# A change to a kernel

A Trainium2 kernel in Tile for eight cores. Each change is traced through the code before it is run; then its result is given, and at the end why.

## The inputs

From the reference program:

~~~python
kernel_name = 'mk_prb_d1_jaxref_r4_bb6ff9'
~~~

The reference program's inputs, by name, type and shape, before any split over the cores:

~~~text
L0_attn_x: bfloat16 [8, 512, 256]
L0_attn_Wq: bfloat16 [256, 256]
L0_attn_bq: bfloat16 [256]
L0_attn_Wk: bfloat16 [256, 256]
L0_attn_bk: bfloat16 [256]
L0_attn_Wv: bfloat16 [256, 256]
L0_attn_bv: bfloat16 [256]
L0_attn_Wo: bfloat16 [256, 256]
L0_attn_bo: bfloat16 [256]
L0_attn_Aq: bfloat16 [8, 256]
L0_attn_Bq: bfloat16 [256, 8]
L0_attn_Av: bfloat16 [8, 256]
L0_attn_Bv: bfloat16 [256, 8]
L0_ffn_router_w: bfloat16 [256, 8]
L0_ffn_router_b: bfloat16 [8]
L0_ffn_we_gate: bfloat16 [8, 256, 256]
L0_ffn_we_up: bfloat16 [8, 256, 256]
L0_ffn_we_down: bfloat16 [8, 256, 256]
~~~

## The kernel

This version passes the check below.

~~~python
import contextlib
import concourse.bass as bass
import concourse.tile as tile
from concourse import mybir
from concourse.libnrt import PhysicalAddress
from concourse.masks import make_identity
from concourse.replica_groups import get_dma_mask_from_physical
from concourse.libnrt import logical_to_physical_core_id
BF16 = mybir.dt.bfloat16
F32 = mybir.dt.float32
AF = mybir.ActivationFunctionType
OP = mybir.AluOpType
AX = mybir.AxisListType
H, D, C, T, E = 16, 16, 256, 512, 8
NQ = 4
P = 128
NB = 16
LIMIT = 256.0 * 256.0
ET = mybir.EngineType
DELAY = 4
def input_shard_spec():
    return {"L0_attn_x": (("core_a", "core_b", "hbm"), None, None)}
def kernel(tc, ins, outs):
    nc = tc.nc
    out = outs[0]
    x_d = ins["L0_attn_x"]
    G = lambda n: ins["L0_attn_" + n]
    Fm = lambda n: ins["L0_ffn_" + n]
    with (
        tc.sbuf_pool(name="const", bufs=1) as cp,
        tc.sbuf_pool(name="work", bufs=3) as wp,
        tc.sbuf_pool(name="pp", bufs=6) as ppool,
        tc.sbuf_pool(name="aa", bufs=2 * (DELAY + 2)) as ap_,
        tc.psum_pool(name="ps_s", bufs=2) as ps_s,
        tc.psum_pool(name="ps_o", bufs=1) as ps_o,
        tc.psum_pool(name="ps_g", bufs=2) as ps_g,
        tc.psum_pool(name="ps_y", bufs=1) as ps_y,
        tc.manual_schedule(),
        contextlib.ExitStack() as stack,
    ):
        warm = cp.tile([P, P], BF16, name="warm")
        nc.vector.memset(warm[:], 0.0)
        A = cp.tile([P, 2, C], BF16, name="A_qv")
        Bl = cp.tile([P, 2, 2, P], BF16, name="B_qv")
        nc.vector.memset(Bl[:], 0.0)
        nc.vector.memset(A[:], 0.0)
        eps_t = cp.tile([P, 1], F32, name="eps_t")
        nc.vector.memset(eps_t[:], 1e-5)
        ones_b = cp.tile([P, P], BF16, name="ones_b")
        nc.vector.memset(ones_b[:], 1.0)
        x_sb = cp.tile([P, NQ, C], BF16, name="x_sb")
        xr = x_d[0].rearrange("(c p) f -> p c f", p=P)
        nc.sync.dma_start(out=x_sb[:, 0:2], in_=xr[:, 0:2])
        nc.scalar.dma_start(out=x_sb[:, 2:4], in_=xr[:, 2:4])
        def loadw(name, eng):
            t = cp.tile([P, 2, C], BF16, name="w_" + name)
            eng.dma_start(out=t[:], in_=G(name).rearrange("(k p) f -> p k f", p=P))
            return t
        Wk = loadw("Wk", nc.sync)
        nc.sync.dma_start(out=Bl[:, 0, :, 0:8], in_=G("Bq").rearrange("(k p) r -> p k r", p=P))
        nc.sync.dma_start(out=Bl[:, 1, :, 0:8], in_=G("Bv").rearrange("(k p) r -> p k r", p=P))
        Wq = loadw("Wq", nc.sync)
        rw = cp.tile([P, 2, E], BF16, name="rw")
        nc.sync.dma_start(out=rw[:], in_=Fm("router_w").rearrange("(k p) e -> p k e", p=P))
        nc.scalar.dma_start(out=A[0:8, 0], in_=G("Aq")[:, :])
        nc.scalar.preload_act_table_set("sqrt_and_others")
        ident = cp.tile([P, P], BF16, name="ident")
        make_identity(nc, ident[:])
        bqk = cp.tile([P, 2, 2], BF16, name="bqk")
        nc.gpsimd.dma_start(out=bqk[:, 1], in_=G("bk").rearrange("(k p) -> p k", p=P))
        nc.gpsimd.dma_start(out=bqk[:, 0], in_=G("bq").rearrange("(k p) -> p k", p=P))
        nc.sync.dma_start(out=A[0:8, 1], in_=G("Av")[:, :])
        Wv = loadw("Wv", nc.sync)
        bvb = cp.tile([P, C], BF16, name="bvb")
        bob = cp.tile([P, C], BF16, name="bob")
        rbb = cp.tile([P, E], BF16, name="rbb")
        nc.sync.dma_start(out=bvb[:], in_=G("bv")[None, :].to_broadcast([P, C]))
        nc.sync.dma_start(out=rbb[:], in_=Fm("router_b")[None, :].to_broadcast([P, E]))
        wg = cp.tile([P, E, 2, C], BF16, name="wg")
        wu = cp.tile([P, E, 2, C], BF16, name="wu")
        wd = cp.tile([P, E, 2, C], BF16, name="wd")
        def loade(t, n, lo, hi):
            nc.sync.dma_start(out=t[:, lo:hi], in_=Fm(n)[lo:hi].rearrange("e (k p) f -> p e k f", p=P))
        loade(wg, "we_gate", 0, 2)
        loade(wu, "we_up", 0, 2)
        Wo = loadw("Wo", nc.sync)
        nc.sync.dma_start(out=bob[:], in_=G("bo")[None, :].to_broadcast([P, C]))
        loade(wg, "we_gate", 2, 4)
        loade(wu, "we_up", 2, 4)
        loade(wd, "we_down", 0, 2)
        for lo in (4, 6):
            loade(wg, "we_gate", lo, lo + 2)
            loade(wu, "we_up", lo, lo + 2)
            loade(wd, "we_down", lo - 2, lo)
        loade(wd, "we_down", 6, 8)
        pari = cp.tile([P, 8], F32, name="pari")
        nc.gpsimd.memset(pari[:], 1.0)
        nc.gpsimd.affine_select(
            out=pari[:], in_=pari[:], compare_op=OP.is_ge, fill=0.0, base=0,
            pattern=[[-16, 8]], channel_multiplier=1,
        )
        nc.gpsimd.affine_select(
            out=pari[:], in_=pari[:], compare_op=OP.is_ge, fill=0.0, base=15,
            pattern=[[16, 8]], channel_multiplier=-1,
        )
        par = cp.tile([P, 2], F32, name="par")
        for j in range(2):
            nc.gpsimd.tensor_tensor(out=par[:, j : j + 1], in0=pari[:, j : j + 1], in1=pari[:, j + 2 : j + 3], op=OP.add)
            nc.gpsimd.tensor_tensor(out=par[:, j : j + 1], in0=par[:, j : j + 1], in1=pari[:, j + 4 : j + 5], op=OP.add)
            nc.gpsimd.tensor_tensor(out=par[:, j : j + 1], in0=par[:, j : j + 1], in1=pari[:, j + 6 : j + 7], op=OP.add)
        hmask = cp.tile([P, 8], BF16, name="hmask")
        nc.gpsimd.tensor_copy(out=hmask[:], in_=pari[:])
        def keep_warm(n):
            for _ in range(n):
                nc.tensor.matmul(ob[:, 0:P], lhsT=warm[:], rhs=warm[:], start=True, stop=True)
        ob = ps_o.tile([P, 512], F32, name="ob")
        yb = ps_y.tile([P, 2, C], F32, name="yb")
        for _ in range(18):
            nc.tensor.matmul(ob[:, 0:P], lhsT=warm[:], rhs=warm[:], start=True, stop=True)
        mv = cp.tile([P, NQ, 2], F32, name="mv")
        rstd = cp.tile([P, NQ], F32, name="rstd")
        xn = cp.tile([P, NQ, C], BF16, name="xn")
        bqkf = cp.tile([P, 2, 2], F32, name="bqkf")
        bkm = cp.tile([P, 2, 2], F32, name="bkm")
        WkT = cp.tile([P, 2, C], BF16, name="WkT")
        WqT = cp.tile([P, 2, C], BF16, name="WqT")
        WvT = cp.tile([P, 2, C], BF16, name="WvT")
        WoT = cp.tile([P, 2, C], BF16, name="WoT")
        BT = cp.tile([P, 2, C], BF16, name="BT")
        xT = cp.tile([P, 2, T], BF16, name="xT")
        xnT = cp.tile([P, 2, T], BF16, name="xnT")
        def stats(cs):
            sts = []
            for c in cs:
                st = wp.tile([P, 6], F32, name="st")
                nc.vector.bn_stats(out=st[:], in_=x_sb[:, c])
                sts.append(st)
            for c, st in zip(cs, sts):
                nc.vector.bn_aggr(out=mv[:, c], in_=st[:])
        def wT(w, lora, pt):
            for kc in range(2):
                for kd in range(2):
                    o = pt[:, kc, kd * P : (kd + 1) * P]
                    nc.tensor.matmul(o, lhsT=w[:, kd, kc * P : (kc + 1) * P], rhs=ident[:], start=True, stop=lora is None)
                    if lora is not None:
                        nc.tensor.matmul(o, lhsT=A[:, lora, kc * P : (kc + 1) * P], rhs=BT[:, lora, kd * P : (kd + 1) * P], start=False, stop=True)
        def transposes(pt, src, cs):
            for i, c in enumerate(cs):
                for k in range(2):
                    nc.tensor.transpose(pt[:, k, i], src[:, c, k * P : (k + 1) * P], ident[:])
        flat = lambda t: t[:].rearrange("p k c t -> p k (c t)")
        half = lambda t, h: t[:, :, h * 2 * P : (h + 1) * 2 * P]
        def norm(eng, c):
            eng.tensor_scalar(
                out=xn[:, c], in0=x_sb[:, c], scalar1=mv[:, c, 0:1], scalar2=rstd[:, c : c + 1],
                op0=OP.subtract, op1=OP.mult,
            )
        stats((0, 1))
        stats((2, 3))
        pr0 = ps_g.tile([P, 2, 2, P], BF16, name="pr0", tag="g")
        transposes(pr0, x_sb, (0, 1))
        nc.scalar.copy(out=half(xT, 0), in_=flat(pr0))
        pr1 = ps_g.tile([P, 2, 2, P], BF16, name="pr1", tag="g")
        transposes(pr1, x_sb, (2, 3))
        nc.scalar.copy(out=half(xT, 1), in_=flat(pr1))
        hw = ps_s.tile([P, 2, C], F32, name="hw", tag="S")
        wT(Wk, None, hw)
        nc.scalar.copy(out=WkT[:], in_=hw[:])
        ptb = ps_g.tile([P, C], F32, name="ptb", tag="g")
        for k in range(2):
            nc.tensor.matmul(ptb[:, k * P : (k + 1) * P], lhsT=Bl[:, 0, k], rhs=ident[:], start=True, stop=True)
        nc.vector.tensor_scalar(out=BT[:, 0], in0=ptb[:], scalar1=4.0, scalar2=None, op0=OP.mult)
        nc.scalar.activation(out=rstd[:], in_=mv[:, :, 1], func=AF.Sqrt, bias=eps_t[:])
        nc.scalar.preload_act_table_set("exp_and_others")
        keep_warm(3)
        hw2 = ps_s.tile([P, 2, C], F32, name="hw2", tag="S")
        wT(Wq, 0, hw2)
        nc.scalar.copy(out=WqT[:], in_=hw2[:])
        pr = ps_g.tile([P, NQ + 1, E], F32, name="pr", tag="g")
        for c in range(NQ):
            for kc in range(2):
                nc.tensor.matmul(pr[:, c], lhsT=xT[:, kc, c * P : (c + 1) * P], rhs=rw[:, kc], start=kc == 0, stop=kc == 1)
        for kc in range(2):
            nc.tensor.matmul(pr[:, NQ], lhsT=ones_b[:], rhs=rw[:, kc], start=kc == 0, stop=kc == 1)
        keep_warm(2)
        nc.vector.reciprocal(out=rstd[:], in_=rstd[:])
        nc.gpsimd.tensor_copy(out=bqkf[:], in_=bqk[:])
        for j in range(2):
            nc.gpsimd.tensor_scalar(out=bkm[:, j], in0=bqkf[:, 1], scalar1=par[:, j : j + 1], scalar2=None, op0=OP.mult)
        for c in range(NQ):
            norm(nc.vector, c)
        px = ps_s.tile([P, 2, 2, P], BF16, name="px", tag="S")
        transposes(px, xn, (0, 1))
        nc.vector.tensor_copy(out=half(xnT, 0), in_=flat(px))
        px2 = ps_g.tile([P, 2, 2, P], BF16, name="px2", tag="g")
        transposes(px2, xn, (2, 3))
        keep_warm(6)
        nc.vector.tensor_copy(out=half(xnT, 1), in_=flat(px2))
        rs = cp.tile([P, NQ + 1, E], F32, name="rs")
        nc.vector.tensor_copy(out=rs[:], in_=pr[:])
        bc = lambda ap: ap.to_broadcast([P, NQ, E])
        tmp = cp.tile([P, NQ, E], F32, name="tmp")
        lg = cp.tile([P, NQ, E], F32, name="lg")
        nc.gpsimd.tensor_tensor(out=tmp[:], in0=rs[:, NQ : NQ + 1].to_broadcast([P, NQ, E]), in1=bc(mv[:, :, 0:1]), op=OP.mult)
        nc.gpsimd.tensor_tensor(out=lg[:], in0=rs[:, 0:NQ], in1=tmp[:], op=OP.subtract)
        nc.gpsimd.tensor_tensor(out=lg[:], in0=lg[:], in1=bc(rstd[:, :, None]), op=OP.mult)
        nc.gpsimd.tensor_tensor(out=lg[:], in0=lg[:], in1=rbb[:, None, :].to_broadcast([P, NQ, E]), op=OP.add)
        qT = cp.tile([P, 2, T], BF16, name="qT")
        kM = cp.tile([P, 2, 2, T], BF16, name="kM")
        def proj(o, w, g, h, sl=None):
            sl = sl or slice(h * 2 * P, (h + 1) * 2 * P)
            for kc in range(2):
                nc.tensor.matmul(o[:, sl], lhsT=w[:, kc, g * P : (g + 1) * P], rhs=xnT[:, kc, sl], start=kc == 0, stop=kc == 1)
        def k_act(o, j, g, sl=slice(0, T)):
            nc.scalar.activation(out=kM[:, j, g, sl], in_=o[:, sl], func=AF.Identity, bias=bkm[:, j, g : g + 1], scale=par[:, j : j + 1])
        def k_dve(o, j, g, sl=slice(0, T)):
            nc.vector.tensor_scalar(out=kM[:, j, g, sl], in0=o[:, sl], scalar1=bqkf[:, 1, g : g + 1], scalar2=par[:, j : j + 1], op0=OP.add, op1=OP.mult)
        def q_ev(eng, o, g, sl=slice(0, T)):
            if eng is nc.scalar:
                nc.scalar.activation(out=qT[:, g, sl], in_=o[:, sl], func=AF.Identity, bias=bqkf[:, 0, g : g + 1])
            else:
                nc.vector.tensor_scalar(out=qT[:, g, sl], in0=o[:, sl], scalar1=bqkf[:, 0, g : g + 1], scalar2=None, op0=OP.add)
        pq0 = ps_s.tile([P, P], F32, name="pq0", tag="S")
        yf = yb[:].rearrange("p a c -> p (a c)")
        proj(ob, WkT, 0, 0)
        proj(pq0, WqT, 0, 0, slice(0, P))
        proj(yf, WkT, 0, 1)
        k_act(ob, 0, 0, slice(0, 2 * P))
        k_dve(yf, 0, 0, slice(2 * P, T))
        q_ev(nc.scalar, pq0, 0, slice(0, P))
        ptiles = {}
        po_t = {}
        gu_t = {}
        a3_t = {}
        y_t = {}
        wb = cp.tile([P, NQ, E, P], BF16, name="wb")
        xb = cp.tile([P, NQ, C], F32, name="xb")
        res = cp.tile([P, NQ, C], BF16, name="res")
        def S(b):
            q, g, p = b // 4, (b % 4) // 2, b % 2
            sa = ps_s.tile([P, 2, 4, P], F32, name="sa", tag="S")
            sb = ps_s.tile([P, 2, 4, P], F32, name="sb", tag="S")
            for kc in range(4):
                for r in range(4):
                    nc.tensor.matmul(
                        (sa, sb)[r // 2][:, r % 2, kc], lhsT=kM[32 * r : 32 * r + 32, p, g, kc * P : (kc + 1) * P],
                        rhs=qT[32 * r : 32 * r + 32, g, q * P : (q + 1) * P], start=True, stop=True,
                    )
            return sa, sb
        def EXP(b, st):
            ps = []
            for s in st:
                pt = ppool.tile([P, 2, 4, P], BF16, name="pexp")
                nc.scalar.activation(out=pt[:], in_=s[:], func=AF.Exp, scale=0.25)
                ps.append(pt)
            ptiles[b] = ps
        def AV(b):
            q, g, p = b // 4, (b % 4) // 2, b % 2
            if b % 4 == 0:
                po_t[q] = ob[:, 0 : H * (D + 1)].rearrange("p (h d) -> p h d", d=D + 1)
            po = po_t[q]
            ps = ptiles.pop(b)
            for r in range(4):
                h = g * 8 + 2 * r + p
                for kc in range(4):
                    nc.tensor.matmul(po[:, h], lhsT=ps[r // 2][:, r % 2, kc], rhs=v1[:, kc, h], start=kc == 0, stop=kc == 3)
        def pair(b, only):
            return [2 * (b % 4) + i for i in range(2) if only is None or i == only]
        def GU(b, only=None):
            q = b // 4
            for e in pair(b, only):
                gu = ps_g.tile([P, 2, 2, P], F32, name="gu", tag="g")
                for a, w in ((0, wg), (1, wu)):
                    for f in range(2):
                        for kc in range(2):
                            nc.tensor.matmul(gu[:, a, f], lhsT=w[:, e, kc, f * P : (f + 1) * P], rhs=xnT[:, kc, q * P : (q + 1) * P], start=kc == 0, stop=kc == 1)
                gu_t[q, e] = gu
        th_t = {}
        def TH(b, only=None):
            q = b // 4
            for e in pair(b, only):
                th = wp.tile([P, 2, P], BF16, name="th")
                nc.scalar.activation(out=th[:], in_=gu_t[q, e][:, 0], func=AF.Tanh, scale=0.5)
                th_t[q, e] = th
        def AA(b, only=None):
            q = b // 4
            for e in pair(b, only):
                gu, th = gu_t.pop((q, e)), th_t.pop((q, e))
                a1 = wp.tile([P, 2, P], BF16, name="a1")
                nc.vector.scalar_tensor_tensor(out=a1[:], in0=th[:], scalar=1.0, in1=gu[:, 0], op0=OP.add, op1=OP.mult)
                a2 = ap_.tile([P, 2, P], BF16, name="a2")
                nc.vector.tensor_tensor(out=a2[:], in0=a1[:], in1=gu[:, 1], op=OP.mult)
                a3_t[q, e] = a2
        def EW(b, only=None):
            TH(b, only)
            AA(b, only)
        def WT(b, only=None, eng=nc.gpsimd):
            q = b // 4
            for e in pair(b, only):
                a2 = a3_t[q, e]
                a3 = ap_.tile([P, 2, P], BF16, name="a3")
                eng.tensor_tensor(out=a3[:], in0=a2[:], in1=wb[:, q, e, None, :].to_broadcast([P, 2, P]), op=OP.mult)
                a3_t[q, e] = a3
        def DN(b, only=None):
            q = b // 4
            if b % 4 == 0:
                y_t[q] = yb[:, q % 2]
            for e in pair(b, only):
                a3 = a3_t.pop((q, e))
                for f in range(2):
                    nc.tensor.matmul(y_t[q], lhsT=a3[:, f], rhs=wd[:, e, f], start=e == 0 and f == 0, stop=e == E - 1 and f == 1)
        on_t = {}
        def NORM(q):
            po = po_t[q]
            rc = wp.tile([P, H], F32, name="rc")
            nc.vector.reciprocal(out=rc[:], in_=po[:, :, D])
            on = wp.tile([P, C], BF16, name="on")
            nc.vector.tensor_tensor(
                out=on[:].rearrange("p (h d) -> p h d", d=D), in0=po[:, :, 0:D],
                in1=rc[:, :, None].to_broadcast([P, H, D]), op=OP.mult,
            )
            on_t[q] = on
        def OTR(q, ev=nc.vector.tensor_copy):
            pot = ob[:, 384:512].bitcast(BF16).rearrange("p (k t) -> p k t", k=2)
            for k in range(2):
                nc.tensor.transpose(pot[:, k], on_t[q][:, k * P : (k + 1) * P], ident[:])
            oT = wp.tile([P, 2, P], BF16, name="oT")
            ev(out=oT[:], in_=pot)
            on_t[q] = oT
        def OPROJ(q):
            oT = on_t.pop(q)
            for k in range(2):
                nc.tensor.matmul(y_t[q], lhsT=oT[:, k], rhs=WoT[:, k], start=False, stop=False)
        def RES(q):
            nc.vector.tensor_tensor(out=res[:, q], in0=y_t[q], in1=xb[:, q], op=OP.add)
        lands = [cp.tile([P, 8, C], BF16, name=f"land{q}") for q in range(NQ)]
        groups = [list(range(8))]
        cc = stack.enter_context(tc.collective(replica_groups=groups, shared_outs=[l[:] for l in lands], sems=NQ))
        def SEND(q):
            land = lands[q]
            recv = cc.sems[q]
            for arm in tc.SwitchCoreId([mybir.EngineType.Pool, mybir.EngineType.SP], n=128):
                rank = arm.logical % 8
                me = arm.pa
                root = PhysicalAddress.from_phys(
                    logical_to_physical_core_id(arm.logical - rank, arm.node_id_4), node_id=arm.node_id_4
                )
                if rank == 0:
                    if q == 0:
                        cc.wait_entry_barrier(synchronizes=[l[:] for l in lands])
                    n = sum(
                        bin(get_dma_mask_from_physical(logical_to_physical_core_id(arm.logical + r, arm.node_id_4), me.phys)).count("1")
                        for r in range(1, 8)
                    )
                    cc.wait_inc(recv, n, acquire=[land[:]])
                    nc.sync.dma_start(out=out[0, q * P : (q + 1) * P], in_=res[:, q])
                    nc.sync.dma_start(out=out[1:8, q * P : (q + 1) * P].rearrange("b p f -> p b f"), in_=land[:, 1:8])
                else:
                    cc.remote_dma(
                        land[:, rank], res[:, q], remote_sem=recv, pid=root.pnc, routing_id=root.rid,
                        dma_engine_mask=get_dma_mask_from_physical(me.phys, root.phys),
                    )
        sqq = cp.tile([P, 2, T], BF16, name="sqq")
        sqk = cp.tile([P, 2, 2, T], BF16, name="sqk")
        m1 = cp.tile([P, 2], BF16, name="m1")
        m2 = cp.tile([1, 2], F32, name="m2")
        flag = cp.tile([1, 1], mybir.dt.int32, name="flag")
        nrm = ob[:, 272:400].rearrange("p (a c g h) -> p a c g h", a=2, c=4, g=2)
        def SQK(g):
            nc.gpsimd.tensor_tensor(out=sqk[:, :, g], in0=kM[:, :, g], in1=kM[:, :, g], op=OP.mult)
        def SQQ():
            nc.vector.tensor_tensor(out=sqq[:], in0=qT[:], in1=qT[:], op=OP.mult)
        def NRMK():
            for g in range(2):
                for c in range(NQ):
                    for j in range(2):
                        nc.tensor.matmul(nrm[:, 1, c, g], lhsT=sqk[:, j, g, c * P : (c + 1) * P], rhs=hmask[:], start=j == 0, stop=j == 1)
        def NRMQ():
            for g in range(2):
                for c in range(NQ):
                    nc.tensor.matmul(nrm[:, 0, c, g], lhsT=sqq[:, g, c * P : (c + 1) * P], rhs=hmask[:], start=True, stop=True)
        def FLAG1():
            nc.vector.tensor_reduce(out=m1[:], in_=ob[:, 272:400].rearrange("p (a n) -> p a n", a=2), op=OP.max, axis=AX.X)
        mT = ob[0:1, 272:400].bitcast(BF16).rearrange("p (a n) -> p a n", a=2)
        def FLAG2():
            for j in range(2):
                nc.tensor.transpose(mT[:, j], m1[:, j : j + 1], ident[:])
        def FLAG3():
            nc.vector.tensor_reduce(out=m2[:], in_=mT, op=OP.max, axis=AX.X)
            nc.vector.tensor_scalar(out=flag[:], in0=m2[:, 0:1], scalar1=m2[:, 1:2], scalar2=LIMIT, op0=OP.mult, op1=OP.is_gt)
        def TRUE_MAX(st):
            kS = cp.tile([P, 2, T], BF16, name="tm_k")
            vS = cp.tile([P, NQ, 8, D + 1], BF16, name="tm_v")
            wS = cp.tile([P, C], BF16, name="tm_w")
            qS = cp.tile([P, P], BF16, name="tm_q")
            with tc.For_i(0, 2) as g:
                nc.vector.tensor_copy(out=kS[:], in_=kM[:, :, bass.ds(g, 1)].rearrange("p j a t -> p j (a t)"))
                nc.vector.tensor_copy(out=vS[:], in_=v1[:, :, bass.ds(g * 8, 8)])
                nc.vector.tensor_copy(out=wS[:], in_=WoT[:, bass.ds(g, 1)].rearrange("p a c -> p (a c)"))
                with tc.For_i(0, NQ) as q:
                    nc.vector.tensor_copy(out=qS[:], in_=qT[:, bass.ds(g, 1), bass.ds(q * P, P)].rearrange("p a t -> p (a t)"))
                    po = ob[:, 0 : 8 * (D + 1)].rearrange("p (h d) -> p h d", d=D + 1)
                    pot = ob[:, 136:200].bitcast(BF16)
                    tp = ob[:, 256:512].bitcast(BF16).rearrange("p (k t) -> p k t", k=NQ)
                    yo = ob[:, 256:512]
                    s_ = yb[:].rearrange("p a c -> p (a c)")
                    for h in range(8):
                        rows = slice(32 * (h // 2), 32 * (h // 2) + 32)
                        nc.tensor.matmul(s_, lhsT=qS[rows], rhs=kS[rows, h % 2], start=True, stop=True)
                        mxn = wp.tile([P, 1], F32, name="tm_m")
                        nc.vector.tensor_reduce(out=mxn[:], in_=s_, op=OP.max, axis=AX.X)
                        nc.vector.tensor_scalar(out=mxn[:], in0=mxn[:], scalar1=-0.25, scalar2=None, op0=OP.mult)
                        pe = wp.tile([P, T], BF16, name="tm_p")
                        nc.scalar.activation(out=pe[:], in_=s_, func=AF.Exp, bias=mxn[:], scale=0.25)
                        for kc in range(NQ):
                            nc.tensor.transpose(tp[:, kc], pe[:, kc * P : (kc + 1) * P], ident[:])
                        pT = wp.tile([P, NQ, P], BF16, name="tm_pT")
                        nc.vector.tensor_copy(out=pT[:], in_=tp)
                        for kc in range(NQ):
                            nc.tensor.matmul(po[:, h], lhsT=pT[:, kc], rhs=vS[:, kc, h], start=kc == 0, stop=kc == 3)
                    rc = wp.tile([P, 8], F32, name="tm_rc")
                    nc.vector.reciprocal(out=rc[:], in_=po[:, :, D])
                    on = wp.tile([P, P], BF16, name="tm_on")
                    nc.vector.tensor_tensor(
                        out=on[:].rearrange("p (h d) -> p h d", d=D), in0=po[:, :, 0:D],
                        in1=rc[:, :, None].to_broadcast([P, 8, D]), op=OP.mult,
                    )
                    nc.tensor.transpose(pot, on[:], ident[:])
                    oT = wp.tile([P, P], BF16, name="tm_oT")
                    nc.vector.tensor_copy(out=oT[:], in_=pot)
                    nc.tensor.matmul(yo, lhsT=oT[:], rhs=wS[:], start=True, stop=True)
                    xq = xb[:, bass.ds(q, 1)].rearrange("p a c -> p (a c)")
                    nc.vector.tensor_tensor(out=xq, in0=xq, in1=yo, op=OP.add)
            nc.vector.memset(qT[:], 0.0)
            nc.vector.memset(WoT[:], 0.0)
            nc.vector.memset(ob[:], 1.0)
            for pt in ptiles[3]:
                nc.vector.memset(pt[:], 1.0)
            for s4 in st:
                nc.vector.memset(s4[:], 0.0)
        st = S(0)
        EXP(0, st)
        ptb1 = ps_g.tile([P, C], F32, name="ptb1", tag="g")
        for k in range(2):
            nc.tensor.matmul(ptb1[:, k * P : (k + 1) * P], lhsT=Bl[:, 1, k], rhs=ident[:], start=True, stop=True)
        k_dve(ob, 1, 0, slice(0, 2 * P))
        k_dve(yf, 1, 0, slice(2 * P, T))
        nc.vector.tensor_scalar(out=BT[:, 1], in0=ptb1[:], scalar1=4.0, scalar2=None, op0=OP.mult)
        mx = cp.tile([P, NQ, 8], F32, name="mx")
        for c in range(NQ):
            nc.vector.max(out=mx[:, c], in_=lg[:, c])
        ex = cp.tile([P, NQ, E], F32, name="ex")
        nc.gpsimd.tensor_tensor(out=ex[:], in0=lg[:], in1=bc(mx[:, :, 0:1]), op=OP.subtract)
        nc.gpsimd.tensor_scalar(out=ex[:], in0=ex[:], scalar1=-80.0, scalar2=None, op0=OP.max)
        msk = cp.tile([P, NQ, E], F32, name="msk")
        nc.vector.tensor_tensor(out=msk[:], in0=lg[:], in1=bc(mx[:, :, 1:2]), op=OP.is_ge)
        pk1 = ob
        for h in range(2):
            proj(pk1, WkT, 1, h)
        k_dve(pk1, 0, 1)
        ptv = ps_g.tile([P, 2, C], F32, name="ptv", tag="g")
        wT(Wv, 1, ptv)
        nc.vector.tensor_copy(out=WvT[:], in_=ptv[:])
        pq1 = ps_g.tile([P, T], F32, name="pq1", tag="g")
        for h in range(2):
            proj(pq1, WqT, 1, h)
        nc.scalar.activation(out=ex[:], in_=ex[:], func=AF.Exp)
        SQK(0)
        nc.gpsimd.tensor_tensor(out=ex[:], in0=ex[:], in1=msk[:], op=OP.mult)
        v1 = cp.tile([P, NQ, H, D + 1], BF16, name="v1")
        nc.gpsimd.memset(v1[:, :, :, D : D + 1], 1.0)
        k_dve(pk1, 1, 1)
        SQK(1)
        nc.gpsimd.tensor_tensor(out=xb[:], in0=x_sb[:], in1=bob[:, None, :].to_broadcast([P, NQ, C]), op=OP.add)
        st = S(1)
        q_ev(nc.scalar, pq1, 1)
        EXP(1, st)
        def v_half(c2):
            pv = ps_g.tile([P, 2, C], F32, name="pv", tag="g")
            for i in range(2):
                c = 2 * c2 + i
                for kc in range(2):
                    nc.tensor.matmul(pv[:, i], lhsT=xnT[:, kc, c * P : (c + 1) * P], rhs=WvT[:, kc], start=kc == 0, stop=kc == 1)
            nc.vector.tensor_tensor(
                out=v1[:, 2 * c2 : 2 * c2 + 2, :, 0:D], in0=pv[:].rearrange("p i (h d) -> p i h d", d=D),
                in1=bvb[:].rearrange("p (h d) -> p h d", d=D)[:, None].to_broadcast([P, 2, H, D]), op=OP.add,
            )
        v_half(0)
        v_half(1)
        pq0b = yf
        proj(pq0b, WqT, 0, 0, slice(P, T))
        GU(0, 0)
        sm = cp.tile([P, NQ], F32, name="sm")
        nc.vector.reduce_sum(out=sm[:], in_=ex[:], axis=AX.X)
        nc.vector.reciprocal(out=sm[:], in_=sm[:])
        wr = cp.tile([P, NQ, E], BF16, name="wr")
        nc.vector.tensor_scalar(out=sm[:], in0=sm[:], scalar1=0.5, scalar2=None, op0=OP.mult)
        nc.vector.tensor_tensor(out=wr[:], in0=ex[:], in1=bc(sm[:, :, None]), op=OP.mult)
        EW(0, 0)
        st = S(2)
        EXP(2, st)
        GU(0, 1)
        AV(0)
        AV(1)
        q_ev(nc.vector, pq0b, 0, slice(P, T))
        SQQ()
        NRMK()
        prt = yf[0 : NQ * E, 0:64].bitcast(BF16)
        nc.tensor.transpose(prt, wr[:].rearrange("p c e -> p (c e)"), ident[:])
        wrT = cp.tile([NQ * E, P], BF16, name="wrT")
        nc.vector.tensor_copy(out=wrT[:], in_=prt)
        wr_d = tc.dram_tile([NQ * E, P], BF16, name="wr_d")
        nc.sync.dma_start(out=wr_d[:], in_=wrT[:])
        for lo, hi in ((0, 1), (1, 4)):
            nc.sync.dma_start(
                out=wb[:, lo:hi].rearrange("p c e t -> p (c e t)"),
                in_=wr_d[lo * E : hi * E].rearrange("j t -> (j t)")[None, :].to_broadcast([P, (hi - lo) * E * P]),
            )
        GU(1, 0)
        EW(0, 1)
        st = S(3)
        NRMQ()
        FLAG1()
        EW(1, 0)
        EXP(3, st)
        GU(1, 1)
        AV(2)
        FLAG2()
        FLAG3()
        wT(Wo, None, yb)
        GU(2, 0)
        TH(1, 1)
        nc.scalar.copy(out=WoT[:], in_=yb[:])
        for b in range(4, NB):
            st = S(b)
            if b == 4:
                unsafe = nc.values_load(flag[:], engines=[ET.PE, ET.Activation, ET.DVE, ET.Pool, ET.SP], min_val=0, max_val=1)
                with tc.If(unsafe > 0, preferred_fallthrough_block=False):
                    TRUE_MAX(st)
                AA(1, 1)
                EW(2, 0)
            EXP(b, st)
            AV(b - 1)
            if b % 4 == 0:
                NORM(b // 4 - 1)
            if b >= DELAY + 1:
                d = b - DELAY - 1
                if d % 4 == 0:
                    OTR(d // 4)
                DN(d)
                if d % 4 == 1:
                    OPROJ(d // 4)
                if d % 4 == 3:
                    RES(d // 4)
            WT(b - 4)
            if b > DELAY + 1 and (b - DELAY - 1) % 4 == 0:
                SEND((b - DELAY - 1) // 4 - 1)
            GU(b - 2, 1)
            GU(b - 1, 0)
            EW(b - 2, 1)
            EW(b - 1, 0)
        GU(NB - 2, 1)
        AV(NB - 1)
        DN(NB - 5)
        WT(NB - 4)
        RES(2)
        GU(NB - 1, 0)
        EW(NB - 2, 1)
        DN(NB - 4)
        WT(NB - 3)
        NORM(3)
        GU(NB - 1, 1)
        EW(NB - 1, 0)
        OTR(3, nc.scalar.copy)
        DN(NB - 3)
        OPROJ(3)
        WT(NB - 2)
        EW(NB - 1, 1)
        WT(NB - 1, 0, nc.vector)
        WT(NB - 1, 1, nc.vector)
        SEND(2)
        DN(NB - 2)
        DN(NB - 1)
        RES(3)
        SEND(3)
~~~

## The check

Each version is built for the chip and then run in the instruction-level simulator with its race detector on. The run must end, and the outputs must be finite and agree with the reference within bounds. A version can fail by a data race, a semaphore race, a deadlock, NaN or inf, wrong values, a read of memory that it has not written, or a refusal by the build. The simulator fills memory that was never written with NaN and refuses most reads of bytes that still belong to an earlier tile. Tile gives a tile its slot at its first write; tiles of one tag take their slots in the order in which the code first writes them, while other ready work may be reordered; a deadlock over slots is found when the kernel is built.

## Change 1, to the kernel above

~~~diff
--- before.py
+++ after.py
@@ -17,7 +17,8 @@
 NB = 16
 LIMIT = 256.0 * 256.0
 ET = mybir.EngineType
-DELAY = 4
+CAP = 64
+LAG = 2
 def input_shard_spec():
     return {"L0_attn_x": (("core_a", "core_b", "hbm"), None, None)}
 def kernel(tc, ins, outs):
@@ -30,7 +31,7 @@
         tc.sbuf_pool(name="const", bufs=1) as cp,
         tc.sbuf_pool(name="work", bufs=3) as wp,
         tc.sbuf_pool(name="pp", bufs=6) as ppool,
-        tc.sbuf_pool(name="aa", bufs=2 * (DELAY + 2)) as ap_,
+        tc.sbuf_pool(name="aa", bufs=4) as ap_,
         tc.psum_pool(name="ps_s", bufs=2) as ps_s,
         tc.psum_pool(name="ps_o", bufs=1) as ps_o,
         tc.psum_pool(name="ps_g", bufs=2) as ps_g,
@@ -110,6 +111,19 @@
             nc.gpsimd.tensor_tensor(out=par[:, j : j + 1], in0=par[:, j : j + 1], in1=pari[:, j + 6 : j + 7], op=OP.add)
         hmask = cp.tile([P, 8], BF16, name="hmask")
         nc.gpsimd.tensor_copy(out=hmask[:], in_=pari[:])
+        tri = cp.tile([P, P], BF16, name="tri")
+        nc.gpsimd.memset(tri[:], 1.0)
+        nc.gpsimd.affine_select(
+            out=tri[:], in_=tri[:], compare_op=OP.is_ge, fill=0.0, base=0, pattern=[[1, P]], channel_multiplier=-1
+        )
+        iota_f = cp.tile([P, CAP], BF16, name="iota_f")
+        nc.gpsimd.iota(out=iota_f[:], pattern=[[1, CAP]], base=1, channel_multiplier=0, allow_small_or_imprecise_dtypes=True)
+        iota_p = cp.tile([P, 1], F32, name="iota_p")
+        for h in range(2):
+            nc.gpsimd.iota(
+                out=iota_p[h * CAP : (h + 1) * CAP], pattern=[[0, 1]], base=1, channel_multiplier=1,
+                allow_small_or_imprecise_dtypes=True,
+            )
         def keep_warm(n):
             for _ in range(n):
                 nc.tensor.matmul(ob[:, 0:P], lhsT=warm[:], rhs=warm[:], start=True, stop=True)
@@ -231,9 +245,10 @@
         ptiles = {}
         po_t = {}
         gu_t = {}
-        a3_t = {}
         y_t = {}
-        wb = cp.tile([P, NQ, E, P], BF16, name="wb")
+        pw = cp.tile([P, 2, NQ, 2, 4], BF16, name="pw")
+        wbp = cp.tile([P, NQ, 2, 4, P], BF16, name="wbp")
+        onehot = cp.tile([P, NQ, 4, 2, CAP], BF16, name="onehot")
         xb = cp.tile([P, NQ, C], F32, name="xb")
         res = cp.tile([P, NQ, C], BF16, name="res")
         def S(b):
@@ -264,51 +279,72 @@
                 h = g * 8 + 2 * r + p
                 for kc in range(4):
                     nc.tensor.matmul(po[:, h], lhsT=ps[r // 2][:, r % 2, kc], rhs=v1[:, kc, h], start=kc == 0, stop=kc == 3)
-        def pair(b, only):
-            return [2 * (b % 4) + i for i in range(2) if only is None or i == only]
-        def GU(b, only=None):
-            q = b // 4
-            for e in pair(b, only):
-                gu = ps_g.tile([P, 2, 2, P], F32, name="gu", tag="g")
-                for a, w in ((0, wg), (1, wu)):
+        def ONEHOT(eng, q, lo=0, hi=4):
+            k = hi - lo
+            eng.tensor_tensor(
+                out=onehot[:, q, lo:hi], in0=iota_f[:, None, None, :].to_broadcast([P, k, 2, CAP]),
+                in1=pw[:, :, q, 1, lo:hi].rearrange("p h j -> p j h")[:, :, :, None].to_broadcast([P, k, 2, CAP]), op=OP.is_equal,
+            )
+        xg_t, th_t, a2_t, pd_t, ds_t, ow_t = {}, {}, {}, {}, {}, {}
+        gd_t = {}
+        def gd(b):
+            if b not in gd_t:
+                gd_t[b] = ps_g.tile([P, 2, C], F32, name="gd", tag="g")
+            return gd_t[b]
+        def GA(n, b):
+            q, j = n // 4, n % 4
+            pg = gd(b)[:, 0].rearrange("p (k s) -> p k s", k=2)
+            for k in range(2):
+                nc.tensor.matmul(
+                    pg[:, k], lhsT=xn[:, q, k * P : (k + 1) * P], rhs=onehot[:, q, j].rearrange("p h s -> p (h s)"), start=True, stop=True
+                )
+            xg = ap_.tile([P, 2, P], BF16, name="xg")
+            nc.vector.tensor_copy(out=xg[:], in_=pg)
+            xg_t[n] = xg
+        def GU(n):
+            gu = ps_g.tile([P, 2, 2, 2, CAP], F32, name="gu", tag="g")
+            xg = xg_t.pop(n)
+            for a, w in ((0, wg), (1, wu)):
+                for h in range(2):
                     for f in range(2):
                         for kc in range(2):
-                            nc.tensor.matmul(gu[:, a, f], lhsT=w[:, e, kc, f * P : (f + 1) * P], rhs=xnT[:, kc, q * P : (q + 1) * P], start=kc == 0, stop=kc == 1)
-                gu_t[q, e] = gu
-        th_t = {}
-        def TH(b, only=None):
-            q = b // 4
-            for e in pair(b, only):
-                th = wp.tile([P, 2, P], BF16, name="th")
-                nc.scalar.activation(out=th[:], in_=gu_t[q, e][:, 0], func=AF.Tanh, scale=0.5)
-                th_t[q, e] = th
-        def AA(b, only=None):
-            q = b // 4
-            for e in pair(b, only):
-                gu, th = gu_t.pop((q, e)), th_t.pop((q, e))
-                a1 = wp.tile([P, 2, P], BF16, name="a1")
-                nc.vector.scalar_tensor_tensor(out=a1[:], in0=th[:], scalar=1.0, in1=gu[:, 0], op0=OP.add, op1=OP.mult)
-                a2 = ap_.tile([P, 2, P], BF16, name="a2")
-                nc.vector.tensor_tensor(out=a2[:], in0=a1[:], in1=gu[:, 1], op=OP.mult)
-                a3_t[q, e] = a2
-        def EW(b, only=None):
-            TH(b, only)
-            AA(b, only)
-        def WT(b, only=None, eng=nc.gpsimd):
-            q = b // 4
-            for e in pair(b, only):
-                a2 = a3_t[q, e]
-                a3 = ap_.tile([P, 2, P], BF16, name="a3")
-                eng.tensor_tensor(out=a3[:], in0=a2[:], in1=wb[:, q, e, None, :].to_broadcast([P, 2, P]), op=OP.mult)
-                a3_t[q, e] = a3
-        def DN(b, only=None):
-            q = b // 4
-            if b % 4 == 0:
+                            nc.tensor.matmul(
+                                gu[:, a, h, f], lhsT=w[:, 2 * (n % 4) + h, kc, f * P : (f + 1) * P],
+                                rhs=xg[:, kc, h * CAP : (h + 1) * CAP], start=kc == 0, stop=kc == 1,
+                            )
+            gu_t[n] = gu
+        def TH(n):
+            th = ap_.tile([P, 2, 2, CAP], BF16, name="th")
+            nc.scalar.activation(out=th[:], in_=gu_t[n][:, 0], func=AF.Tanh, scale=0.5)
+            th_t[n] = th
+        def AA(n):
+            gu, th = gu_t.pop(n), th_t.pop(n)
+            a1 = ap_.tile([P, 2, 2, CAP], BF16, name="a1")
+            nc.vector.scalar_tensor_tensor(out=a1[:], in0=th[:], scalar=1.0, in1=gu[:, 0], op0=OP.add, op1=OP.mult)
+            a2 = ap_.tile([P, 2, 2, CAP], BF16, name="a2")
+            nc.vector.tensor_tensor(out=a2[:], in0=a1[:], in1=gu[:, 1], op=OP.mult)
+            a2_t[n] = a2
+        def DD(n, b, ev=nc.vector.tensor_copy):
+            pd = gd(b)[:, 1]
+            a2 = a2_t.pop(n)
+            for f in range(2):
+                for h in range(2):
+                    nc.tensor.matmul(pd[h * CAP : (h + 1) * CAP], lhsT=a2[:, h, f], rhs=wd[:, 2 * (n % 4) + h, f], start=f == 0, stop=f == 1)
+            ds = ap_.tile([P, C], BF16, name="ds")
+            ev(out=ds[:], in_=pd)
+            ds_t[n] = ds
+        def OW(n):
+            q, j = n // 4, n % 4
+            ow = ap_.tile([P, P], BF16, name="ow")
+            om = wp.tile([P, P], BF16, name="om")
+            nc.gpsimd.tensor_scalar(out=om[:], in0=wbp[:, q, 1, j], scalar1=iota_p[:], scalar2=None, op0=OP.is_equal)
+            nc.gpsimd.tensor_tensor(out=ow[:], in0=om[:], in1=wbp[:, q, 0, j], op=OP.mult)
+            ow_t[n] = ow
+        def SC(n):
+            q, j = n // 4, n % 4
+            if j == 0:
                 y_t[q] = yb[:, q % 2]
-            for e in pair(b, only):
-                a3 = a3_t.pop((q, e))
-                for f in range(2):
-                    nc.tensor.matmul(y_t[q], lhsT=a3[:, f], rhs=wd[:, e, f], start=e == 0 and f == 0, stop=e == E - 1 and f == 1)
+            nc.tensor.matmul(y_t[q], lhsT=ow_t.pop(n)[:], rhs=ds_t.pop(n)[:], start=j == 0, stop=j == 3)
         on_t = {}
         def NORM(q):
             po = po_t[q]
@@ -365,6 +401,7 @@
         m1 = cp.tile([P, 2], BF16, name="m1")
         m2 = cp.tile([1, 2], F32, name="m2")
         flag = cp.tile([1, 1], mybir.dt.int32, name="flag")
+        cmax = cp.tile([1, 1], F32, name="cmax")
         nrm = ob[:, 272:400].rearrange("p (a c g h) -> p a c g h", a=2, c=4, g=2)
         def SQK(g):
             nc.gpsimd.tensor_tensor(out=sqk[:, :, g], in0=kM[:, :, g], in1=kM[:, :, g], op=OP.mult)
@@ -387,8 +424,9 @@
                 nc.tensor.transpose(mT[:, j], m1[:, j : j + 1], ident[:])
         def FLAG3():
             nc.vector.tensor_reduce(out=m2[:], in_=mT, op=OP.max, axis=AX.X)
-            nc.vector.tensor_scalar(out=flag[:], in0=m2[:, 0:1], scalar1=m2[:, 1:2], scalar2=LIMIT, op0=OP.mult, op1=OP.is_gt)
-        def TRUE_MAX(st):
+            nc.vector.tensor_scalar(out=m2[:, 0:1], in0=m2[:, 0:1], scalar1=m2[:, 1:2], scalar2=LIMIT, op0=OP.mult, op1=OP.is_gt)
+            nc.vector.scalar_tensor_tensor(out=flag[:], in0=cmax[:], scalar=float(CAP), in1=m2[:, 0:1], op0=OP.is_gt, op1=OP.max)
+        def SLOW(st):
             kS = cp.tile([P, 2, T], BF16, name="tm_k")
             vS = cp.tile([P, NQ, 8, D + 1], BF16, name="tm_v")
             wS = cp.tile([P, C], BF16, name="tm_w")
@@ -431,6 +469,32 @@
                     nc.tensor.matmul(yo, lhsT=oT[:], rhs=wS[:], start=True, stop=True)
                     xq = xb[:, bass.ds(q, 1)].rearrange("p a c -> p (a c)")
                     nc.vector.tensor_tensor(out=xq, in0=xq, in1=yo, op=OP.add)
+            wS3 = [cp.tile([P, 2, C], BF16, name=f"dm_w{i}") for i in range(3)]
+            xS = cp.tile([P, 2, P], BF16, name="dm_x")
+            w1 = cp.tile([P, 1], F32, name="dm_w1")
+            gu = ob[:].rearrange("p (a f t) -> p a f t", a=2, f=2)
+            with tc.For_i(0, 4) as j:
+                for h in range(2):
+                    for wS_, w in zip(wS3, (wg, wu, wd)):
+                        nc.vector.tensor_copy(out=wS_[:], in_=w[:, bass.ds(j * 2 + h, 1)].rearrange("p e k f -> p (e k) f"))
+                    with tc.For_i(0, NQ) as q:
+                        nc.vector.tensor_copy(out=xS[:], in_=xnT[:, :, bass.ds(q * P, P)])
+                        nc.vector.tensor_copy(out=w1[:], in_=pw[:, h, bass.ds(q, 1), 0, bass.ds(j, 1)].rearrange("p a b -> p (a b)"))
+                        for a in range(2):
+                            for f in range(2):
+                                for kc in range(2):
+                                    nc.tensor.matmul(gu[:, a, f], lhsT=wS3[a][:, kc, f * P : (f + 1) * P], rhs=xS[:, kc], start=kc == 0, stop=kc == 1)
+                        th = wp.tile([P, 2, P], BF16, name="dm_th")
+                        nc.scalar.activation(out=th[:], in_=gu[:, 0], func=AF.Tanh, scale=0.5)
+                        a1 = wp.tile([P, 2, P], BF16, name="dm_a1")
+                        nc.vector.scalar_tensor_tensor(out=a1[:], in0=th[:], scalar=1.0, in1=gu[:, 0], op0=OP.add, op1=OP.mult)
+                        a2 = wp.tile([P, 2, P], BF16, name="dm_a2")
+                        nc.vector.tensor_tensor(out=a2[:], in0=a1[:], in1=gu[:, 1], op=OP.mult)
+                        for f in range(2):
+                            nc.tensor.matmul(yb[:, 0], lhsT=a2[:, f], rhs=wS3[2][:, f], start=f == 0, stop=f == 1)
+                        xq = xb[:, bass.ds(q, 1)].rearrange("p a c -> p (a c)")
+                        nc.vector.scalar_tensor_tensor(out=xq, in0=yb[:, 0], scalar=w1[:], in1=xq, op0=OP.mult, op1=OP.add)
+            nc.vector.memset(wbp[:], 0.0)
             nc.vector.memset(qT[:], 0.0)
             nc.vector.memset(WoT[:], 0.0)
             nc.vector.memset(ob[:], 1.0)
@@ -452,12 +516,21 @@
         ex = cp.tile([P, NQ, E], F32, name="ex")
         nc.gpsimd.tensor_tensor(out=ex[:], in0=lg[:], in1=bc(mx[:, :, 0:1]), op=OP.subtract)
         nc.gpsimd.tensor_scalar(out=ex[:], in0=ex[:], scalar1=-80.0, scalar2=None, op0=OP.max)
-        msk = cp.tile([P, NQ, E], F32, name="msk")
+        msk = cp.tile([P, NQ, E], BF16, name="msk")
         nc.vector.tensor_tensor(out=msk[:], in0=lg[:], in1=bc(mx[:, :, 1:2]), op=OP.is_ge)
         pk1 = ob
         for h in range(2):
             proj(pk1, WkT, 1, h)
         k_dve(pk1, 0, 1)
+        mskf = msk[:].rearrange("p c e -> p (c e)")
+        nc.tensor.matmul(yf[:, 0 : NQ * E], lhsT=tri[:], rhs=mskf, start=True, stop=True)
+        nc.tensor.matmul(yf[0:1, 64 : 64 + NQ * E], lhsT=ones_b[:, 0:1], rhs=mskf, start=True, stop=True)
+        hqj = lambda ap: ap.rearrange("p q (j h) -> p h q j", h=2)
+        nc.vector.tensor_tensor(
+            out=pw[:, :, :, 1], in0=hqj(yf[:, 0 : NQ * E].rearrange("p (q e) -> p q e", e=E)), in1=hqj(msk[:]), op=OP.mult
+        )
+        nc.vector.tensor_reduce(out=cmax[:], in_=yf[0:1, 64 : 64 + NQ * E], op=OP.max, axis=AX.X)
+        ONEHOT(nc.vector, 0, 0, 1)
         ptv = ps_g.tile([P, 2, C], F32, name="ptv", tag="g")
         wT(Wv, 1, ptv)
         nc.vector.tensor_copy(out=WvT[:], in_=ptv[:])
@@ -465,10 +538,11 @@
         for h in range(2):
             proj(pq1, WqT, 1, h)
         nc.scalar.activation(out=ex[:], in_=ex[:], func=AF.Exp)
-        SQK(0)
         nc.gpsimd.tensor_tensor(out=ex[:], in0=ex[:], in1=msk[:], op=OP.mult)
+        ONEHOT(nc.vector, 0, 1, 4)
         v1 = cp.tile([P, NQ, H, D + 1], BF16, name="v1")
         nc.gpsimd.memset(v1[:, :, :, D : D + 1], 1.0)
+        SQK(0)
         k_dve(pk1, 1, 1)
         SQK(1)
         nc.gpsimd.tensor_tensor(out=xb[:], in0=x_sb[:], in1=bob[:, None, :].to_broadcast([P, NQ, C]), op=OP.add)
@@ -489,97 +563,105 @@
         v_half(1)
         pq0b = yf
         proj(pq0b, WqT, 0, 0, slice(P, T))
-        GU(0, 0)
+        GA(0, 1)
         sm = cp.tile([P, NQ], F32, name="sm")
         nc.vector.reduce_sum(out=sm[:], in_=ex[:], axis=AX.X)
         nc.vector.reciprocal(out=sm[:], in_=sm[:])
-        wr = cp.tile([P, NQ, E], BF16, name="wr")
         nc.vector.tensor_scalar(out=sm[:], in0=sm[:], scalar1=0.5, scalar2=None, op0=OP.mult)
-        nc.vector.tensor_tensor(out=wr[:], in0=ex[:], in1=bc(sm[:, :, None]), op=OP.mult)
-        EW(0, 0)
+        nc.vector.tensor_tensor(out=pw[:, :, :, 0], in0=hqj(ex[:]), in1=hqj(bc(sm[:, :, None])), op=OP.mult)
         st = S(2)
         EXP(2, st)
-        GU(0, 1)
         AV(0)
         AV(1)
+        GU(0)
         q_ev(nc.vector, pq0b, 0, slice(P, T))
         SQQ()
+        prt = yf[0 : 2 * NQ * E, 0:64].bitcast(BF16)
+        nc.tensor.transpose(prt, pw[:].rearrange("p h q a j -> p (h q a j)"), ident[:])
+        pwT = cp.tile([2 * NQ * E, P], BF16, name="pwT")
+        nc.vector.tensor_copy(out=pwT[:], in_=prt)
+        pw_d = tc.dram_tile([2, NQ * 8, P], BF16, name="pw_d")
+        nc.sync.dma_start(out=pw_d[:].rearrange("h j t -> (h j) t"), in_=pwT[:])
+        for lo, hi in ((0, 1), (1, 4)):
+            for h in range(2):
+                nc.sync.dma_start(
+                    out=wbp[h * CAP : (h + 1) * CAP, lo:hi].rearrange("p q a j t -> p (q a j t)"),
+                    in_=pw_d[h, lo * 8 : hi * 8].rearrange("j t -> (j t)")[None, :].to_broadcast([CAP, (hi - lo) * 8 * P]),
+                )
+        GA(1, 2)
+        TH(0)
+        st = S(3)
+        AA(0)
         NRMK()
-        prt = yf[0 : NQ * E, 0:64].bitcast(BF16)
-        nc.tensor.transpose(prt, wr[:].rearrange("p c e -> p (c e)"), ident[:])
-        wrT = cp.tile([NQ * E, P], BF16, name="wrT")
-        nc.vector.tensor_copy(out=wrT[:], in_=prt)
-        wr_d = tc.dram_tile([NQ * E, P], BF16, name="wr_d")
-        nc.sync.dma_start(out=wr_d[:], in_=wrT[:])
-        for lo, hi in ((0, 1), (1, 4)):
-            nc.sync.dma_start(
-                out=wb[:, lo:hi].rearrange("p c e t -> p (c e t)"),
-                in_=wr_d[lo * E : hi * E].rearrange("j t -> (j t)")[None, :].to_broadcast([P, (hi - lo) * E * P]),
-            )
-        GU(1, 0)
-        EW(0, 1)
-        st = S(3)
         NRMQ()
         FLAG1()
-        EW(1, 0)
         EXP(3, st)
-        GU(1, 1)
+        ONEHOT(nc.vector, 1)
         AV(2)
         FLAG2()
         FLAG3()
         wT(Wo, None, yb)
-        GU(2, 0)
-        TH(1, 1)
+        GU(1)
+        GA(2, 3)
+        DD(0, 3)
+        TH(1)
         nc.scalar.copy(out=WoT[:], in_=yb[:])
         for b in range(4, NB):
+            n = b - LAG
             st = S(b)
             if b == 4:
                 unsafe = nc.values_load(flag[:], engines=[ET.PE, ET.Activation, ET.DVE, ET.Pool, ET.SP], min_val=0, max_val=1)
                 with tc.If(unsafe > 0, preferred_fallthrough_block=False):
-                    TRUE_MAX(st)
-                AA(1, 1)
-                EW(2, 0)
+                    SLOW(st)
+                OW(0)
+                OW(1)
+            else:
+                TH(n - 1)
             EXP(b, st)
+            GA(n + 1, b)
+            AA(n - 1)
             AV(b - 1)
             if b % 4 == 0:
                 NORM(b // 4 - 1)
-            if b >= DELAY + 1:
-                d = b - DELAY - 1
-                if d % 4 == 0:
-                    OTR(d // 4)
-                DN(d)
-                if d % 4 == 1:
-                    OPROJ(d // 4)
-                if d % 4 == 3:
-                    RES(d // 4)
-            WT(b - 4)
-            if b > DELAY + 1 and (b - DELAY - 1) % 4 == 0:
-                SEND((b - DELAY - 1) // 4 - 1)
-            GU(b - 2, 1)
-            GU(b - 1, 0)
-            EW(b - 2, 1)
-            EW(b - 1, 0)
-        GU(NB - 2, 1)
+            if b % 4 == 1:
+                OTR(b // 4 - 1)
+            DD(n - 1, b)
+            if n % 4 == 0 and n // 4 + 1 < NQ and n > 0:
+                ONEHOT(nc.vector, n // 4 + 1)
+            if b > 4:
+                OW(n - 1)
+            GU(n)
+            for i in range(0 if b == 5 else n - 1, n):
+                if b > 4:
+                    SC(i)
+            if b % 4 == 1:
+                OPROJ(b // 4 - 1)
+            if n % 4 == 0 and b > 4:
+                RES(n // 4 - 1)
+                if n > 4:
+                    SEND(n // 4 - 2)
+        TH(NB - LAG - 1)
+        GA(NB - 1, NB)
         AV(NB - 1)
-        DN(NB - 5)
-        WT(NB - 4)
-        RES(2)
-        GU(NB - 1, 0)
-        EW(NB - 2, 1)
-        DN(NB - 4)
-        WT(NB - 3)
+        AA(NB - LAG - 1)
+        DD(NB - 3, NB)
         NORM(3)
-        GU(NB - 1, 1)
-        EW(NB - 1, 0)
+        OW(NB - 3)
+        GU(NB - 2)
+        SC(NB - 3)
+        TH(NB - 2)
         OTR(3, nc.scalar.copy)
-        DN(NB - 3)
+        AA(NB - 2)
+        DD(NB - 2, NB + 1)
+        OW(NB - 2)
+        GU(NB - 1)
         OPROJ(3)
-        WT(NB - 2)
-        EW(NB - 1, 1)
-        WT(NB - 1, 0, nc.vector)
-        WT(NB - 1, 1, nc.vector)
+        TH(NB - 1)
+        SC(NB - 2)
+        OW(NB - 1)
+        AA(NB - 1)
         SEND(2)
-        DN(NB - 2)
-        DN(NB - 1)
+        DD(NB - 1, NB + 2)
+        SC(NB - 1)
         RES(3)
         SEND(3)
~~~

### Trace

1. The diff in order.
- Constants: `DELAY` goes; `CAP = 64` and `LAG = 2` come. Pool `aa` gets 4 buffers.
- Pool-engine constants: `tri`, `iota_f`, `iota_p`.
- `wb` is replaced by `pw` [P,2,4,2,4], `wbp` [P,4,2,4,P] and `onehot` [P,4,4,2,64].
- `GU/EW/WT/DN` become `GA`, `GU`, `TH`, `AA`, `DD`, `OW`, `SC`, with `gd`/`gu` tiles on PSUM tag `g` and `y_t` in `yb`.
- `FLAG3` folds in `cmax`. `SLOW` adds a dense expert loop on `ob` and `yb`, then zeroes `wbp`.
- `msk` becomes BF16; the counts go into `yf`. `SQK(0)` and `NRMK` move.
- `pw_d` replaces `wr_d`, with four broadcast loads.
- The main loop and the tail are rewritten.

2. Positions. `tri` keeps 1 where i - p >= 0, so `lhsT=tri` gives token i the sum of `msk` over p <= i: an inclusive rank, one column per (q,e). It is multiplied by `msk`, so unselected tokens hold 0. The rank is at most 128 and exact in BF16. `iota_f` runs 1..64, so 0 never matches. `hqj` splits e = 2j+h; `GU` and `DD` index weights with `2 * (n % 4) + h`. These agree.

3. Does the count matmul destroy live data in `yf`? `yf` is the `yb` bank. `k_dve(yf, 1, 0, slice(2 * P, T))` reads columns 256..511 earlier in the code. The new writes cover 0..31 and row 0 of 64..95. The PSUM page of the Trainium skill says first_mm clears bits, not data, and no open group is in that bank. The multiply has one PSUM input (`yf`) and one SBUF input (`msk`), as the same page requires. `cmax` reads exactly the 32 written columns.

4. First writes of `pw`. `ONEHOT` reads only index a=1, written just before it. The a=0 half is written from `ex` and `sm` before `nc.tensor.transpose(prt, pw...)`. Flattened (h q a j) is 64 rows, and `prt` = `yf[0:64, 0:64]` seen as BF16 is [64,128]. Row h*32+q*8+a*4+j matches `pw_d[h, lo * 8 : hi * 8]` and `wbp`'s (q a j t). Halves h=0 and h=1 cover partitions 0-63 and 64-127; ranges (0,1) and (1,4) cover every q. All of `wbp` is written.

5. Gather and scatter. `GA` contracts 128 tokens of `xn` with `onehot[:, q, j]`, giving [128 features, 128 slots] for each k; `pg` is 2 x 128 fp32, half a bank. Empty slots become 0, not unwritten data. `OW` compares `wbp[:, q, 1, j]` with `iota_p`, meant to be 1..64 in both partition halves, and multiplies by the weight. `iota_p` is filled by two calls with the same `base=1`, so the second half relies on the channel count starting at the operand's first partition. The Trainium skill does not say; the printed split is consistent with that meaning. `SC` contracts the 128 slots back to tokens. The 0.5 of the tanh form is in `sm`.

6. `DD` writes `pd[0:64]` and `pd[64:128]` with f outer and h inner. Could the second `start` clear the first group? The two lie in quadrants 0-1 and 2-3, and the PSUM page gives the zero region as bank x written quadrants, so they are independent. M=64 at start partition 64 is a 32-aligned column position. The same bank's `pg` group is already closed, and its data stays.

7. Slots of tag `g`, two banks. Order: gd1, gu0, gd2, gu1, gd3, gd4, gu2, gd5, gu3. gd1 follows pv0, and gu0 follows pv1. gd2 takes gd1's slot after the xg copy. gu1 takes gd2's after its xg copy, and gd3 takes gu0's after `AA(0)`; both stand earlier. At b=4, `GA(3,4)` first-writes gd4 while gu1 still awaits `AA(1)`. Must gd4 have gu1's slot? Slots come from a free pool, and gd3's last reader, the copy in `DD(0,3)`, is earlier. So gd4 takes gd3's and gu2 takes gu1's after `AA(1)`. Middle trip b=9: gd9 after `DD(5,8)`; gu7 after `AA(6)`. Tail: gd16, gu14, gd17 after `DD(13,16)`, gu15 after `AA(14)`, gd18 after `DD(14,17)`. No first write needs a later reader.

8. `aa` tags, four slots each. `ow` and `ds` are held longest: items 0, 1, 2 until b=5, when `SC(0..2)` run. That is three. xg holds about two, th/a1/a2 fewer. `pexp`: at `EXP(2)` batches 0, 1, 2 make six of six, then `AV(0)` and `AV(1)` run before `EXP(3)`.

9. Index coverage. `SC`: b=5 does 0,1,2; b=6 does 3; b=15 does 12; the tail does 13,14,15. `DD`: 0 before, 1..12 in the loop, 13..15 after. `GU`: 0,1, then 2..13, 14, 15. `TH`: 0,1, then 2..12, 13..15. `AA`: 0, 1..12, 13..15. `OW`: 0,1 at b=4, 2..12, 13..15. `ONEHOT`: q=2 at b=6 before `GA(8)` at b=9; q=3 at b=10 before `GA(12)` at b=13.

10. `yb` accumulation. Both halves share a bank, so a start clears both halves' bits. q=0: `SC(0)` starts at b=5, `OPROJ(0)` follows `SC(2)`, `SC(3)` and `RES(0)` come at b=6; `SC(4)` starts only at b=7. q=2: `OPROJ(2)` at b=13, `RES(2)` at b=14, `SC(12)` at b=15. q=3 ends in the tail before `RES(3)`. Groups never overlap. `SEND(0)` at b=10, `SEND(1)` at b=14, `SEND(2)` and `SEND(3)` at the end each follow their `RES`.

11. `ob`: `AV(0)` and `AV(1)` fill 0..271; `NRMK` and `NRMQ` fill 272..399 before `FLAG1`. `SQK(0)` moves on Pool but stays before `NRMK`. `OTR(0)` at b=5 reads `on`, made by `NORM(0)` at b=4.

12. `SLOW` and the flag. `cmax > 64` is joined by max with the old test into int32. Expected load is 32 per expert per quarter, but if it overflows, the dense loop adds `w1`-weighted outputs to `xb`. `wbp` is then zero, the compare with 1..64 gives 0, and `SC` adds 0. `ob` is reset to 1.0 and `WoT` to 0, so results stay finite. The loop's matmul groups are closed before each read, and `yb[:, 0]` is the only PSUM input of its last op.

13. Cross-engine cycles. `SC(0)` waits on Pool's `OW(0)`, which waits on the `wbp` loads; those need only `pwT`, finished before the loop. DVE at b=4 waits for `GA(3)`, which needs an earlier DVE copy for its slot. Pool reads SBUF only. SBUF growth is small: `onehot` adds 4 KiB, the `dm_` tiles a few more, while `aa` shrinks from 12 to 11 KiB.

14. The forecast is a pass. The riskiest access is gd4's first write with gu1 still live, closed by `ev(out=ds[:], in_=pd)` of `DD(0, 3)`, which frees the other bank. Residual risk sits in the half-partition `iota` and in builder rules for the new operands.

Verdict before the run: it passes the check (chance of passing: 80 in 100).

### Result

The version deadlocked.

~~~text
concourse.bass_interp.DeadlockException: Deadlock detected!
Tile dm_w1_880 (needed by I-909, InstTensorCopy from kernel.py::482) is waiting for a slot of tag 'dm_w1' (without tag= or offset=, a tile's tag is its name) of pool 'const' (bufs=1); all of that tag's slots are held by dm_w1_877.
If the tiles on a line above must be live at the same time, raise bufs= for their tag or give some of them another tag.
Core 0, ins I-921, InstTensorScalarPtr from kernel.py::490 deadlocked waiting for instruction I-909, InstTensorCopy from kernel.py::482 to start in instruction I-921
Core 0, ins I-923, InstTensorTensor from kernel.py::492 deadlocked waiting for instruction I-921, InstTensorScalarPtr from kernel.py::490 to complete in instruction I-923
Core 0, ins I-924, InstMatmult from kernel.py::494 deadlocked waiting for instruction I-923, InstTensorTensor from kernel.py::492 to complete in instruction I-924
Core 0, ins I-925, InstMatmult from kernel.py::494 deadlocked waiting for instruction I-923, InstTensorTensor from kernel.py::492 to complete in instruction I-925
Core 0, ins I-925, InstMatmult from kernel.py::494 deadlocked waiting for instruction I-924, InstMatmult from kernel.py::494 to start in instruction I-925
Core 0, ins I-926, InstTensorScalarPtr from kernel.py::496 deadlocked waiting for instruction I-909, InstTensorCopy from kernel.py::482 to complete in instruction I-926
Core 0, ins I-926, InstTensorScalarPtr from kernel.py::496 deadlocked waiting for instruction I-925, InstMatmult from kernel.py::494 to complete in instruction I-926
Core 0, ins I-926, InstTensorScalarPtr from kernel.py::496 deadlocked waiting for instruction I-923, InstTensorTensor from kernel.py::492 to start in instruction I-926
Core 0, ins I-2852, BassTileRelease from test.py::544 deadlocked waiting for instruction I-921, InstTensorScalarPtr from kernel.py::490 to complete in instruction I-2852
Core 0, ins I-2853, BassTileRelease from kernels/test_kernel
~~~

## Trying a fix

The message says that tile `dm_w1_880`, first written by I-909 at line 482, finds the single slot of tag `dm_w1` in pool `const` held by `dm_w1_877`. In `SLOW`, `name=f"dm_w{i}"` for i = 0, 1, 2 makes `dm_w1` the name of `wS3[1]`, the up weights; `w1` takes `name="dm_w1"` too. Without `tag=` both share one slot. `wS3[1]` is written before the `q` loop and is read by that loop's matmuls on every trip, so it cannot be released before the copy into `w1`, which stands inside the loop. I-921, I-923 to I-925 and I-926 queue behind I-909; the message is cut after I-2853. The added `w1` line set it off. The two live tiles need separate slots; a unique name supplies one. No other added name collides within its pool.

~~~diff
--- before.py
+++ after.py
@@ -472,5 +472,5 @@
             wS3 = [cp.tile([P, 2, C], BF16, name=f"dm_w{i}") for i in range(3)]
             xS = cp.tile([P, 2, P], BF16, name="dm_x")
-            w1 = cp.tile([P, 1], F32, name="dm_w1")
+            w1 = cp.tile([P, 1], F32, name="dm_rw")
             gu = ob[:].rearrange("p (a f t) -> p a f t", a=2, f=2)
             with tc.For_i(0, 4) as j:
~~~

With `dm_rw` as its tag, `w1` gets its own slot of 4 bytes of data per partition, so I-909 no longer waits for `wS3[1]` and the chain behind it can run. The space is negligible. The remaining risk is a fault hidden by this deadlock: the half-partition `iota`, a race around the new gather and scatter tiles, or numerical bounds. The recounted `g` and `aa` slots show no further cycle, so a pass is likely. Chance of passing: 85 in 100.

The patched version passed the check.

The run confirms that the separate name `dm_rw` ends the deadlock and that the rest of the change passes this check; the patched version was not run on a chip. The patch cures the fault: `w1` gets the separate storage that it needs. It adds no order and gives up no part of the change, only a small tile of SBUF. The printed code shows no other name to mend. The pass does not prove that the inputs took the `SLOW` branch.

## Why change 1 failed

The rule is that tiles of one tag share that tag's `bufs` slots, and that a tile without `tag=` or `offset=` takes its name as its tag. It is stated in the message itself. Before the change, `const` also had `bufs=1`, but each name in it belonged to one live tile: generated names such as `land{q}` and the weights' `"w_" + name` met no literal one, and `TRUE_MAX` used distinct `tm_` names.

On a chip. The build stops while the instructions are being ordered, so no program exists and nothing reaches a chip.

The trace in hindsight. Step 12 went through `SLOW` without reading its tile names, and step 13 mentioned "the `dm_` tiles a few more" only as bytes. Step 7 walked the slots of tag `g`, and step 8 covered `aa` and `pexp`; no step listed the tags of the single-buffer pool `cp`. Expanding `f"dm_w{i}"` and following the first `q` trip would have shown the clash. "No first write needs a later reader" holds for tag `g`, but the forecast of a pass treated slots as settled for every tag.

Step 13's "a few more" was also loose: three 1 KiB weight tiles, 512 bytes for `xS` and 4.5 KiB of `wp` tiles come to about 8 KiB. Step 11 is wrong in a way that did no harm: with `h = g * 8 + 2 * r + p`, `AV(0)` and `AV(1)` write only heads 0 to 7, columns 0..135 of `ob`, and `AV(2)` and `AV(3)` write 136..271, while `nrm` starts at 272. The residual risks named in step 14, the half-partition `iota` and the builder rules, did not stop the patched version. The counts in steps 8 to 10 hold.

To carry over. When a change adds tiles to a pool, expand every generated name and compare it with the literal ones. Tiles of one pool without `tag=` or `offset=` that have equal names share the `bufs` slots of one tag. With `bufs=1` that is a single slot, and the build deadlocks if an access that the first tile still needs has to wait behind the second's first write.
